# A change to a kernel

A Trainium2 kernel in raw Bass. Each change is traced through the code before it is run; then its result is given, and at the end why.

## The inputs

From the reference program:

~~~python
kernel_name = 'mk_vit_tower_cls_d1_tok_img768_r4_acf3f7'
~~~

The reference program's inputs, by name, type and shape:

~~~text
x: float32 [64, 3, 224, 224]
cls_tok: float32 [1, 1, 192]
L0_tok_ln_gamma: float32 [3840]
L0_tok_ln_beta: float32 [3840]
L0_tok_W: float32 [3840, 192]
L0_tok_b: float32 [192]
L0_attn_W_qkv: float32 [192, 576]
L0_attn_b_qkv: float32 [576]
L0_attn_W_out: float32 [192, 192]
L0_attn_b_out: float32 [192]
L0_ffn_switch_w: float32 [192, 8]
L0_ffn_switch_b: float32 [8]
L0_ffn_w1: float32 [8, 192, 768]
L0_ffn_b1: float32 [8, 768]
L0_ffn_w2: float32 [8, 768, 192]
L0_ffn_b2: float32 [8, 192]
~~~

## The kernel

This version passes the check below. Parts that the changes do not touch are left out, as marked.

~~~python
from contextlib import ExitStack
import concourse.bass as bass
from concourse import mybir
F32, F16, U32 = mybir.dt.float32, mybir.dt.float16, mybir.dt.uint32
ALU, ACT, AX = mybir.AluOpType, mybir.ActivationFunctionType, mybir.AxisListType
P = 128
IMAGES, SIDE, PATCH, CH = 64, 14, 16, 3
PATCHES = SIDE * SIDE
TOK = PATCHES + 1
REST = PATCHES - P
D, HEADS, HD = 192, 12, 16
TERMS = PATCH * PATCH * CH * 5
FULL, EVEN = 97, 96
KP, KT, SHIFTS = 121, 8, 5
GT = 256
EXPERTS, FF = 8, 768
NTOK = IMAGES * TOK
CAP = int(1.25 * NTOK / EXPERTS)
REC = 196
EPS = 1e-5
SCALE = 64.0
NF = D + EXPERTS
W_SW, W_V = 2 * D, 2 * D + EXPERTS
NW = 3 * D + EXPERTS
REST2 = REST + 2
FAR = float(1 << 22)
PT = 2 * P
PAIRS = (NTOK + EXPERTS * (PT - 1)) // PT
REGION = (NTOK // P + 3) * P
# ... lines 30 to 40 stand in the diff
        name, n = s if isinstance(s, tuple) else (s, 1)
# ... lines 42 to 50 stand in the diff
def starts(s):
    return isinstance(s, int) and s < 0
class Sems:
# ... lines 54 to 59 left out
def wait(eng, sem, value):
    if not (isinstance(value, int) and value <= 0):
        eng.wait_ge(sem, value)
def build(nc, xt, wraw, graw, braw, tokb, cls, wqkv, bqkv, wout, bout, wsw, bsw, w1, b1, w2, b2, consts, consts3, out):
    ctx = ExitStack()
    with ctx:
        sb = lambda name, shape, dt=F32: area.enter_context(nc.sbuf_tensor(name, shape, dt))
        area = ctx
        S = Sems(nc, ctx)
        hp = nc.dram_tensor("hp", (IMAGES * PATCHES, D), F32).ap()
        cst = sb("cst", [P, N_CONST])
        ident = cst[:, C_ID:C_ID + P]
# ... lines 72 to 78 stand in the diff
        xsq = sb("xsq", [KP, KT, GT])
        xss = sb("xss", [KP, GT])
        wr = sb("wr", [KP, KT, SHIFTS, D])
# ... lines 82 to 84 left out
        wfs = sb("wfs", [KP, 2, KT, D + 1], F16)
        xs = sb("xs", [KP, 2, KT, GT], F16)
        brow = sb("brow", [P, D])
        brow0 = sb("brow0", [P, D])
        xst = sb("xst", [P, 2, 4, 2])
# ... lines 90 to 96 stand in the diff
        t1 = sb("t1", [P, 2, 4, 256], F16)
        t2 = sb("t2", [P, 2, 256])
        trih = sb("trih", [P, P], F16)
# ... lines 100 to 117 left out
        kms = sb("kms", [P, 2, 6, 256], F16)
        qt = sb("qt", [P, 6, 256], F16)
        q2t = sb("q2t", [P, 6, 256], F16)
        va = sb("va", [P, 2, 2, HEADS, 32])
        pt = sb("pt", [P, 2, HEADS, TOK])
# ... lines 123 to 129 left out
        code = sb("code", [P, 2, 2])
        oh = sb("oh", [P, 2, 2, EXPERTS], F16)
        cum = sb("cum", [P, 2, 2, EXPERTS], F16)
# ... lines 133 to 142 stand in the diff
        early.close()
        area = ctx
        c3 = sb("c3", [P, N_CONST3])
# ... lines 146 to 151 stand in the diff
        sel = sb("sel", [P, P])
        vals = sb("vals", [P, 4, PAIRS])
# ... lines 154 to 166 stand in the diff
        hh = sb("hh", [P, 2, FT * PT], F16)
# ... lines 168 to 183 stand in the diff
        def run_images(eng, step, prepare=None):
            for s in range(-1, 7):
                step(s, s % 2, s // 2)
                if s < 0 and prepare is not None:
                    prepare()
            with eng.Fori(0, (IMAGES - 8) // 2) as i:
                step(2 * i + 7, 1, i + 3)
                step(2 * i + 8, 0, i + 4)
            for s in range(IMAGES - 1, IMAGES + 4):
# ... lines 193 to 203 left out
        def _(sp):
# ... lines 205 to 219 left out
            for at, c, n, w, b in ((0, 0, 2 * D, wqkv, bqkv), (W_V, 2 * D, D, wqkv, bqkv), (W_SW, 0, EXPERTS, wsw, None)):
                sp.dma_start(wstage[:, 0, at:at + n], w[0:P, c:c + n]).then_inc(S["ws_in"], 16)
# ... lines 222 to 257 left out
        def _(pool):
# ... lines 259 to 272 left out
            def step(s, p, half):
                (a, b, m, c, d), (on_a, on_b, on_m, on_c, on_d) = images_of(s)
                def pixels_low():
                    if embeds(s):
                        pool.wait_ge(S["xs_hi"], s + 2)
                        wait(pool, S["embed"], 4 * (s + 1))
                        at = slice(KT // 2, KT)
# ... lines 280 to 341 left out
                def rotated_low(t):
                    if on_b:
                        pool.wait_ge(S["qk_hi"], 2 * b + t + 1)
                        src = qk[:, t, :].rearrange("p (w h r) -> p w h r", w=2, r=HD)
# ... lines 346 to 360 left out
                        pool.tensor_copy(pall[:, 0, :, bass.ds(d, 1)], rec[:, p, :, D + 2:D + 3]).then_inc(S["pall"], 1)
                        pool.tensor_copy(pall[:, 1, :, bass.ds(d, 1)], code[:, 1, :].unsqueeze(2)).then_inc(S["pall"], 1)
# ... lines 363 to 389 left out
        def _(act):
# ... lines 391 to 395 left out
            def embedding_high():
                for k in range(2):
                    at = slice(KT // 2 * k, KT // 2 * (k + 1))
# ... lines 399 to 406 left out
            def step(s, p, half):
# ... lines 408 to 480 left out
                def again(t):
# ... lines 482 to 521 left out
        def _(pe):
# ... lines 523 to 525 left out
            def bias(k):
                pe.wait_ge(S[f"w_in{k}"], 16)
                for n in range(SHIFTS):
                    rows = KP if n == 0 else FULL
                    last = pe.matmul(ps[:, 4, 0:D], gb[0:rows, 1, k, n:n + 1].broadcast_to([rows, P]), wr[0:rows, k, n, :],
# ... lines 531 to 542 left out
            def weights():
                pe.wait_ge(S["ws_in"], 16 * 13)
                for k in range(2):
                    o, at = ps[:, k, 0:NW // 2], slice(NW // 2 * k, NW // 2 * (k + 1))
# ... lines 547 to 575 left out
            def step(s, p, half):
# ... lines 577 to 677 left out
                def maxima(u):
                    if on_m:
                        pe.wait_ge(S["q_cp"], 2 * m + (1 if u < 3 else 2))
                        wait(pe, S["s_max"], 6 * m + u)
                        for q in range(2):
                            for i in range(2):
                                r = slice(64 * i, 64 * i + 64)
                                last = pe.matmul(ps[:, i, q * TOK:(q + 1) * TOK], qt[r, u, q * P:(q + 1) * P], kms[r, p, u, 0:TOK], start=True, stop=True)
# ... lines 686 to 696 left out
                def arrive():
                    if on_a:
# ... lines 699 to 701 left out
                        for t, n in enumerate((P, REST2)):
                            for c, src in enumerate((s1[0:n, t, 0, 0:P], s1[0:n, t, 1, 0:P], s1[0:n, t, 1, P:256], s1[0:n, t, 0, P:256])):
                                last = pe.transpose(half6[:, c, t * P:t * P + n], src, idh[0:n, 0:n])
                        last.then_inc(S["t1_ps"], 1)
                def prefix():
                    if on_d:
# ... lines 708 to 712 left out
                        for t in range(2):
                            o = ps[:, 4, 256 + t * EXPERTS:256 + (t + 1) * EXPERTS]
                            pe.matmul(o, trih[:, :], oh[:, p, t, :], start=True, stop=False)
                            last = pe.matmul(o, oneh[:, :], cum[:, p, t, :], start=False, stop=True)
# ... lines 717 to 754 left out
        def _(dve):
# ... lines 756 to 778 left out
            for k in range(2):
                at = slice(KT // 2 * k, KT // 2 * (k + 1))
                dve.scalar_tensor_tensor(out=wf[:, at, 0:D], in0=ps[0:KP, 7, 0:D].unsqueeze(1).broadcast_to([KP, KT // 2, D]),
                                         scalar=cst[0:KP, C_CENTRE:C_CENTRE + 1], in1=wf[:, at, 0:D], op0=ALU.mult, op1=ALU.add).then_inc(S["prep"], 1)
            for k in range(2):
                at = slice(KT // 2 * k, KT // 2 * (k + 1))
# ... lines 785 to 795 left out
            def weights():
                for n in range(2):
                    at = slice(NW // 2 * n, NW // 2 * (n + 1))
# ... lines 799 to 816 left out
            class Norm:
                def __init__(self, x, i, n, name):
                    self.x, self.i, self.n, self.name = x, i, n, name
                def sums(self):
# ... lines 821 to 827 left out
            def step(s, p, half):
# ... lines 829 to 834 left out
                def pixels_low():
                    if embeds(s) and not starts(s):
                        dve.wait_ge(S["xs_hi"], s + 2)
                        wait(dve, S["embed"], 4 * (s + 1) - 1)
                        at = slice(0, KT // 2)
# ... lines 840 to 893 left out
                def sums(u):
# ... lines 895 to 963 left out
                def added():
                    if on_d:
# ... lines 966 to 968 left out
                        two = ps[:, 5, 0:2 * NF].rearrange("p (t d) -> p t d", t=2)
# ... lines 970 to 1023 left out
        def early_done(eng):
            eng.wait_ge(S["early"], 4)
# ... lines 1026 to 1032 left out
            for s in range(8 + 8 * whole, PAIRS + 4):
                step(s, s % 2, s % 8, s // 8)
        def within(s, back):
# ... lines 1036 to 1063 stand in the diff
            for q in range(2):
                sp.wait_ge(S[f"sc_done{q}"], 16 * IMAGES)
            sp.wait_ge(S["plan"], PLAN["tails"])
            for e in range(EXPERTS):
                end = sp.value_load(tails[0:1, e:e + 1], min_val=0, max_val=DUMMY - PT)
                for t in range(2):
                    sp.dma_start(records[bass.ds(end + t * P, P), :], padrec[:, :]).then_inc(S["tail_out"], 16)
            for e in range(2, EXPERTS):
# ... lines 1072 to 1078 stand in the diff
                    wait(sp, S[f"y_out{r}"], 32 * q)
                    sp.dma_start(xr[:, r, :, :], records[bass.ds(row, PT), :].rearrange("(t p) c -> p t c", p=P)).then_inc(S[f"x4_in{r}"], 16)
            run_tiles(sp, step)
            for r in range(8):
# ... lines 1083 to 1146 stand in the diff
                    carried(pool)
                    for t in range(2):
                        pool.indirect_dma_start(out, bass.IndirectOffsetOnAxis(ap=xr[:, o, t, REC - 1:REC].bitcast(U32), axis=0), orow[:, p, t, :],
                                                None, bounds_check=NTOK - 1, oob_is_err=False).then_inc(S[f"y_out{o}"], 16)
# ... lines 1151 to 1167 stand in the diff
                def gelu(i):
                    act.wait_ge(S["h_ps"], 3 * (s - 2) + 1 + i)
                    wait(act, S["hl"], 3 * (s - 3))
                    act.activation(hf[:, p, 2 * PT * i:2 * PT * (i + 1)], ps[:, 1 + 3 * p + i, :], ACT.Gelu).then_inc(S["hf"], 1)
                def high(i):
                    act.wait_ge(S["hf"], 3 * (s - 2) + 1 + i)
                    wait(act, S["y_ps"], s - 3)
                    act.activation(hh[:, p, 2 * PT * i:2 * PT * (i + 1)], hf[:, p, 2 * PT * i:2 * PT * (i + 1)], ACT.Copy).then_inc(S["hh"], 1)
                if within(s, 2):
                    gelu(0)
                    high(0)
# ... lines 1179 to 1186 stand in the diff
                if within(s, 1):
                    act.wait_ge(S["t4_ps"], s)
                    wait(act, S["h_ps"], 3 * (s - 2))
                    act.activation(xt4[:, 1 - p, :, :], ps[:, 0, :].bitcast(F16).rearrange("p (c n) -> p c n", c=4), ACT.Copy).then_inc(S["xt4"], 1)
                if within(s, 2):
                    gelu(2)
                    high(2)
            run_tiles(act, step)
        @block.tensor
# ... lines 1196 to 1207 stand in the diff
            total(ps[:, 3, 0:1], block_sum, cols["cnt"][:, :], "sums")
            pe.wait_ge(S["plan"], PLAN["ntile"])
            total(ps[:, 3, 1:2], c3[:, K_UPTO:K_UPTO + P], cols["ntile"][:, :], "sums")
            pe.wait_ge(S["plan"], PLAN["onef"])
            pe.wait_ge(S["plan"], PLAN["dn"])
# ... lines 1213 to 1218 stand in the diff
            pe.wait_ge(S["plan"], PLAN["g_cnt"])
            total(ps[:, 3, 2:3], block_sum, cols["cnt"][:, :], "sums")
            pe.wait_ge(S["plan"], PLAN["tied"])
# ... lines 1222 to 1247 stand in the diff
                    wait(pe, S["hf"], 3 * (s - 3))
                    for f in range(FT):
                        for i, (a, w) in enumerate(((0, 0), (0, 1), (1, 0), (2, 2), (3, 3))):
                            last = pe.matmul(ps[:, 1 + 3 * p + f // 2, (f % 2) * PT:(f % 2 + 1) * PT],
                                             w1s[:, bass.ds(e, 1), w * FF + f * P:w * FF + (f + 1) * P], xt4[:, p, a, :],
                                             start=(i == 0), stop=(i == 4))
                        if f % 2 == 1:
                            last.then_inc(S["h_ps"], 1)
                if within(s, 3):
                    e = expert["before"]
                    pe.wait_ge(S["hh"], 3 * (s - 2))
                    pe.wait_ge(S["hl"], 3 * (s - 2))
                    wait(pe, S["fin"], 2 * (s - 3))
                    for t in range(2):
                        y = ps[:, 7, t * D:(t + 1) * D]
                        pe.matmul(y, oneh[:, :], b2s[:, bass.ds(e, 1), :], start=True, stop=False)
                        for f in range(FT):
                            at = f * PT + t * P
                            for i, (a, w) in enumerate(((hh, 0), (hh, 1), (hl, 0))):
                                last = pe.matmul(y, a[:, 1 - p, at:at + P], w2s[:, bass.ds(e, 1), (2 * f + w) * D:(2 * f + w + 1) * D],
                                                 start=False, stop=(f == FT - 1 and i == 2))
                    last.then_inc(S["y_ps"], 1)
# ... lines 1270 to 1304 stand in the diff
            dve.wait_ge(S["sums"], SUMS["tail"])
            dve.tensor_tensor(tails[:, :], ps[:, 4, 0:EXPERTS], c3[:, K_TAIL:K_TAIL + EXPERTS], ALU.add).then_inc(S["plan"], 1)
            dve.wait_ge(S["plan"], PLAN["end"])
            dve.tensor_tensor(C["start"], C["end"], C["ntile"], ALU.subtract).then_inc(S["plan"], 1)
            dve.wait_ge(S["plan"], PLAN["start"])
            dve.tensor_scalar(ended[:, :], iota, C["end"], first, ALU.is_lt, ALU.mult).then_inc(S["plan"], 1)
            dve.scalar_tensor_tensor(out=C["vrow"], in0=C["start"], scalar=-float(PT), in1=c3[:, K_REGION:K_REGION + 1],
                                     op0=ALU.mult, op1=ALU.add).then_inc(S["plan"], 1)
            dve.wait_ge(S["plan"], PLAN["sel_a"])
            dve.scalar_tensor_tensor(out=sel[:, :], in0=iota, scalar=C["start"], in1=ended[:, :], op0=ALU.is_ge, op1=ALU.mult).then_inc(S["plan"], 1)
            dve.wait_ge(S["plan"], PLAN["sel"])
            dve.wait_ge(S["plan"], PLAN["vrow"])
# ... lines 1317 to 1322 stand in the diff
                count(pe_e[:, :], C["cand"], ALU.is_ge, "cnt", "count")
                dve.tensor_scalar(C["stepc"], C["stepc"], 0.5, None, ALU.mult).then_inc(S["halved"], 1)
                dve.wait_ge(S["halved"], 2 * n + 2)
                dve.wait_ge(S["lo"], n + 1)
                dve.tensor_scalar(C["below"], C["lo"], C["stepc"], None, ALU.add).then_inc(S["halved"], 1)
                if n == 1:
                    dve.wait_ge(S["sums"], SUMS["rows"])
                    dve.tensor_scalar(rowt[:, :], table[:, 0, :], float(DUMMY), None, ALU.add).then_inc(S["plan"], 1)
                    dve.tensor_copy(expt[:, :], table[:, 1, :]).then_inc(S["plan"], 1)
                dve.wait_ge(S["sum_ps"], n + 1)
                dve.scalar_tensor_tensor(out=took, in0=ps[:, 2, 0:1], scalar=float(CAP), in1=C["cand"], op0=ALU.is_ge, op1=ALU.mult).then_inc(S["took"], 1)
                dve.wait_ge(S["took"], n + 1)
                dve.wait_ge(S["halved"], 2 * n + 3)
                dve.scalar_tensor_tensor(out=C["cand"], in0=took, scalar=C["stepc"], in1=C["below"], op0=ALU.add, op1=ALU.max).then_inc(S["cand"], 1)
                dve.tensor_tensor(C["lo"], took, C["lo"], ALU.max).then_inc(S["lo"], 1)
# ... lines 1338 to 1347 stand in the diff
            dve.wait_ge(S["plan"], PLAN["room"])
            dve.tensor_tensor(C["lim"], C["room"], ps[:, 4, 8:9], ALU.subtract).then_inc(S["plan"], 1)
            dve.wait_ge(S["plan"], PLAN["lim"])
# ... lines 1351 to 1401 stand in the diff
    c = np.zeros((P, N_CONST3), np.float32)
    e, k = np.arange(P) // 16, np.arange(P) % 16
    same = e[:, None] == e[None]
# ... lines 1405 to 1410 left out
    c[:, K_TAIL:K_TAIL + EXPERTS] = np.arange(EXPERTS) * REGION + np.arange(P)[:, None]
    c[:, K_FIRST] = k == 0
    c[:, K_CODE] = EXPERTS - e
# ... lines 1414 to 1419 stand in the diff
def kernel(x, cls_tok, L0_tok_ln_gamma, L0_tok_ln_beta, L0_tok_W, **others):
    import numpy as np
    import concourse.bacc as bacc
    from concourse.bass_utils import run_bass_kernel_spmd
    xt, wr, gr, br, mult = lay_out(np.asarray(x), np.asarray(L0_tok_ln_gamma), np.asarray(L0_tok_ln_beta), np.asarray(L0_tok_W))
# ... lines 1425 to 1428 left out
    given.update(c=constants(mult), c3=constants3())
# ... lines 1430 to 1438 left out
def layout():
# ... lines 1440 to 1447 left out
    rows, mult = [], np.zeros(KP, np.float32)
# ... lines 1449 to 1457 left out
def lay_out(x, ln_gamma, ln_beta, w):
    import numpy as np
    rows, mult = layout()
# ... lines 1461 to 1496 left out
~~~

## The check

Each version is built for the chip and then run in the instruction-level simulator with its race detector on. The run must end, and the outputs must be finite and agree with the reference within bounds. A version can fail by a data race, a semaphore race, a deadlock, NaN or inf, wrong values, a read of memory that it has not written, or a refusal by the build. The simulator fills memory that was never written with NaN and refuses most reads of bytes that still belong to an earlier tile.

## Change 1, to the kernel above

~~~diff
--- before.py
+++ after.py
@@ -30,11 +30,11 @@
 DUMMY = EXPERTS * REGION
 CHUNK = NTOK // 16
 FT = FF // P
-STEPS = 29
+STEPS, POWERS = 23, 5
 C_ID, C_TRI, C_COS, C_SIN, C_MULT, C_TOKN, C_VALID, C_FAR, C_SLOT, C_IOTA, C_SQUARE, C_CENTRE = 0, 128, 256, 1024, 1792, 1793, 1795, 1797, 1799, 1807, 1815, 1816
 N_CONST = 1817
 K_BLOCK, K_BEFORE, K_UPTO, K_IOTA, K_IOTA256, K_SEL, K_TAIL = 0, 128, 256, 384, 512, 640, 648
-K_FIRST, K_CODE, K_REGION, K_EXPERT, K_PAD, N_CONST3 = 656, 657, 658, 659, 660, 661
+K_FIRST, K_CODE, K_REGION, K_EXPERT, K_PAD, K_POWER, N_CONST3 = 656, 657, 658, 659, 660, 661, 666
 def after(*steps):
     done, total = {}, 0
     for s in steps:
@@ -42,9 +42,10 @@
         total += n
         done[name] = total
     return done
-PLAN = after("onef", "one788", "pe_e", "n_cnt", "n_e", "ntile", "dn", "end", "tails", "start", "sel_a", "vrow", "sel", ("vals", 2), ("rows", 2),
+PLAN = after(("again", 2), "onef", ("pe_e", 2), "b1_lo", "n_cnt", "power0", "power1", "n_e", "ntile", "dn", "power2", "end", "tails", "start", "sel_a", "vrow", "sel", ("vals", 2), "power3", "power4", "flags",
+             ("rows", 2),
              "g_cnt", "tie", "tied", "room", "lim", "cut_cnt", "val_lo", "cut", "vals_all", "tables")
-SUMS = after("n", "end", "tail", "rows", "g", "before", "cut", "table")
+SUMS = after("n", "end", "tail", "rows", "powers", "g", "before", "cut", "table")
 PREP = after("wz", "ones", "near", "std1", "idh", "trih", "code", "mult", *[(f"fold{k}", SHIFTS - 1) for k in range(KT)], "centre0", "centre1", "low0", "low1",
              "brow", "ps7", ("wcent", 4), ("wot", 2), "wst1", "wst3", "wst3b", ("wfold", 2))
 PREP_PS = after("gs", "bw", ("wsum", 2), ("wo_turn", 2), ("wo_sw", 2))
@@ -72,7 +73,9 @@
         idh = sb("idh", [P, P], F16)
         oneh = sb("oneh", [P, P], F16)
         pall = sb("pall", [P, 2, 2, IMAGES])
-        prow = sb("prow", [IMAGES, 2, TOK])
+        rec = sb("rec", [P, 2, 2, REC])
+        idx = sb("idx", [P, 2, 2], U32)
+        again = sb("again", [P, 2, 2, 4, P])
         ps = ctx.enter_context(nc.psum_tensor("ps", [P, 8, 512], F32))
         area = early = ctx.enter_context(ExitStack())
         xb = sb("xb", [KP, 2, KT, GT])
@@ -90,7 +93,6 @@
         mhalf = sb("mhalf", [P, 2])
         hx = sb("hx", [P, 2, 2, D])
         hr = sb("hr", [P, 2, 2, D])
-        rec = sb("rec", [P, 2, 2, REC])
         wstage = sb("wstage", [P, 3, NW])
         wst = sb("wst", [P, 4, NW], F16)
         s1 = sb("s1", [P, 2, 2, 256], F16)
@@ -133,10 +135,9 @@
         sl = sb("sl", [P, 2, EXPERTS])
         sl2 = sb("sl2", [P, 2, EXPERTS])
         slot = sb("slot", [P, 2])
-        idx = sb("idx", [P, 2, 2], U32)
         tokn = sb("tokn", [P, 2])
         records = nc.dram_tensor("records", (DUMMY + PT, REC), F32).ap()
-        pflat = nc.dram_tensor("pflat", (2, IMAGES, TOK), F32).ap()
+        bflat = nc.dram_tensor("bflat", (2, EXPERTS * FF), F16).ap()
         half6 = ps[:, 6, :].bitcast(F16).rearrange("p (s c) -> p s c", c=256)
         half7 = ps[:, 7, :].bitcast(F16).rearrange("p (s c) -> p s c", c=256)
         full7 = ps[:, 7, :].rearrange("p (s c) -> p s c", c=256)
@@ -146,6 +147,8 @@
         onef = sb("onef", [P, P])
         cols = {n: sb(n, [P, 1]) for n in ("cnt", "n_e", "ntile", "end", "start", "vrow", "lo", "stepc", "cand", "below", "room", "lim", "cutc")}
         dn = sb("dn", [P, EXPERTS])
+        powers = sb("powers", [P, POWERS])
+        flags = sb("flags", [P, POWERS])
         tails = sb("tails", [P, EXPERTS], U32)
         padrec = sb("padrec", [P, REC])
         ended = sb("ended", [P, P])
@@ -154,13 +157,15 @@
         rowt = sb("rowt", [P, PAIRS], U32)
         expt = sb("expt", [P, PAIRS], U32)
         tct = sb("tct", [P, 2, PAIRS])
-        f1 = sb("f1", [P, 2, 3, FF])
+        f1 = sb("f1", [P, 2, 2, FF])
+        b1c = sb("b1c", [P, EXPERTS * FF // P])
+        b1s = sb("b1s", [P, 2, EXPERTS * FF // P], F16)
         f2 = sb("f2", [P, 2, FT, D])
         fb2 = sb("fb2", [P, EXPERTS, D])
         w1s = sb("w1s", [P, EXPERTS, 4 * FF], F16)
         w2s = sb("w2s", [P, EXPERTS, FT * 2 * D], F16)
         b2s = sb("b2s", [P, EXPERTS, D], F16)
-        xn4 = sb("xn4", [P, 2, 2, D])
+        xn4 = sb("xn4", [P, 4, 2, D])
         st4 = sb("st4", [P, 2, 2, 2, 256], F16)
         xt4 = sb("xt4", [P, 2, 4, PT], F16)
         hf = sb("hf", [P, 2, FT * PT])
@@ -168,16 +173,13 @@
         hl = sb("hl", [P, 2, FT * PT], F16)
         small = sb("small", [P, 2, 12])
         keepp = sb("keepp", [P, 4, 2, 2])
+        xr = sb("xr", [P, 8, 2, REC])
         area = counting = ctx.enter_context(ExitStack())
-        eb = sb("eb", [P, 2, CHUNK])
         pe_e = sb("pe_e", [P, CHUNK])
         scr = sb("scr", [P, CHUNK])
-        tie = sb("tie", [P, CHUNK])
         tied = sb("tied", [P, CHUNK])
-        one788 = sb("one788", [P, CHUNK])
         counting.close()
         area = ctx
-        xr = sb("xr", [P, 8, 2, REC])
         base = sb("base", [P, 4, 2, D])
         orow = sb("orow", [P, 2, 2, D])
         block = ctx.enter_context(nc.Block())
@@ -1036,28 +1038,27 @@
             return not isinstance(s, int) or 0 <= s - back < PAIRS
         @block.sync
         def _(sp):
-            sp.wait_ge(S["prow"], 6)
-            sp.dma_start(pflat.rearrange("a i n -> i a n"), prow[:, :, :]).then_inc(S["pf_out"], 16)
             early_done(sp)
             sp.dma_start(c3[:, :], consts3).then_inc(S["c3_in"], 16)
-            sp.wait_ge(S["pf_out"], 16)
-            for e in range(EXPERTS):
-                sp.dma_start(eb[16 * e:16 * e + 16, :, :], pflat.rearrange("a i n -> a (i n)").rearrange("a (c n) -> c a n", c=16)).then_inc(S["eb_in"], 16)
-            sp.wait_ge(S["f_zero"], 2)
-            for r in (0, 32):
-                sp.dma_start(fb2[r:r + 1, :, :], b2.rearrange("(a e) d -> a e d", a=1)).then_inc(S["b2_in"], 16)
+            sp.dma_start(b1c[:, :], b1.rearrange("e (a n) -> (e a) n", a=16)).then_inc(S["c3_in"], 16)
             def weights(e):
                 q = e % 2
-                wait(sp, S["f_hi"], 4 * (e - 1))
-                wait(sp, S["f_lo"], 4 * (e - 1))
+                wait(sp, S["f_hi"], 3 * (e - 1))
+                wait(sp, S["f_lo"], 3 * (e - 1))
                 sp.dma_start(f1[:, q, 0, :], w1[e, 0:P, :]).then_inc(S[f"f_in{q}"], 16)
                 for r in (0, 64):
                     sp.dma_start(f1[r:r + 64, q, 1, :], w1[e, P:D, :]).then_inc(S[f"f_in{q}"], 16)
-                for r in (64, 96):
-                    sp.dma_start(f1[r:r + 1, q, 2, :], b1[e:e + 1, :]).then_inc(S[f"f_in{q}"], 16)
                 sp.dma_start(f2[:, q, :, :], w2[e].rearrange("(f p) d -> p f d", p=P)).then_inc(S[f"f_in{q}"], 16)
             weights(0)
             weights(1)
+            sp.wait_ge(S["plan"], PLAN["b1_lo"])
+            sp.dma_start(bflat.rearrange("s (p n) -> p s n", p=P), b1s[:, :, :]).then_inc(S["b1_out"], 16)
+            sp.wait_ge(S["f_zero"], 3)
+            for r in (0, 32):
+                sp.dma_start(fb2[r:r + 1, :, :], b2.rearrange("(a e) d -> a e d", a=1)).then_inc(S["b2_in"], 16)
+            sp.wait_ge(S["b1_out"], 16)
+            for i, r in enumerate((64, 96)):
+                sp.dma_start(w1s[r:r + 1, :, 3 * FF:4 * FF], bflat[i:i + 1, :].rearrange("a (e n) -> a e n", e=EXPERTS)).then_inc(S["b1_back"], 16)
             sp.wait_ge(S["padrec"], 1)
             for t in range(2):
                 sp.dma_start(records[DUMMY + t * P:DUMMY + (t + 1) * P, :], padrec[:, :]).then_inc(S["pad_out"], 16)
@@ -1072,7 +1073,7 @@
                 weights(e)
             sp.wait_ge(S["tail_out"], 32 * EXPERTS)
             sp.wait_ge(S["pad_out"], 32)
-            sp.wait_ge(S["plan"], PLAN["cut_cnt"])
+            sp.wait_ge(S["plan"], PLAN["rows"])
             def step(s, p, r, q):
                 if within(s, 0):
                     row = sp.value_load(rowt[0:1, bass.ds(s, 1)], min_val=0, max_val=DUMMY)
@@ -1083,64 +1084,60 @@
                 sp.wait_ge(S[f"y_out{r}"], 32 * len(range(r, PAIRS, 8)))
         @block.gpsimd
         def _(pool):
-            for q in range(2):
-                pool.wait_ge(S[f"sc_done{q}"], 16 * IMAGES)
             pool.drain().then_inc(S["early"], 1)
             early_done(pool)
-            for a in (f1[:, 0, 2, :], f1[:, 1, 2, :]):
-                pool.memset(a, 0.0).then_inc(S["f_zero1"], 1)
+            pool.memset(padrec[:, :], 0.0).then_inc(S["f_zero"], 1)
             pool.memset(fb2[:, :, :], 0.0).then_inc(S["f_zero"], 1)
-            pool.wait_ge(S["f_zero1"], 2)
-            pool.wait_ge(S["f_zero"], 1)
-            pool.memset(padrec[:, :], 0.0).then_inc(S["f_zero"], 1)
+            pool.wait_ge(S["f_zero"], 2)
+            pool.memset(w1s[64:P, :, 3 * FF:4 * FF], 0.0).then_inc(S["f_zero"], 1)
+            pool.wait_ge(S["f_zero"], 3)
             pool.memset(st4[:, :, :, :, :], 0.0).then_inc(S["st4_zero"], 1)
-            pool.wait_ge(S["f_zero"], 2)
             pool.wait_ge(S["st4_zero"], 1)
             pool.memset(st4[:, :, :, 0, D:256:32].rearrange("p a t c -> p (a t) c"), 1.0).then_inc(S["st4"], 1)
-            pool.wait_ge(S["c3_in"], 16)
+            pool.wait_ge(S["c3_in"], 32)
             pool.tensor_copy(padrec[:, REC - 1:REC].bitcast(U32), c3[:, K_PAD:K_PAD + 1]).then_inc(S["padrec"], 1)
             def lows(e):
                 q = e % 2
-                pool.wait_ge(S["f_hi"], 4 * (e + 1))
+                pool.wait_ge(S["f_hi"], 3 * (e + 1))
                 hi1, hi2 = w1s[:, e, :], w2s[:, e, :].rearrange("p (f s d) -> p f s d", f=FT, s=2)
                 pool.tensor_tensor(hi1[:, FF:2 * FF], f1[:, q, 0, :], hi1[:, 0:FF], ALU.subtract).then_inc(S["f_lo"], 1)
-                pool.wait_ge(S["f_lo"], 4 * e + 1)
+                pool.wait_ge(S["f_lo"], 3 * e + 1)
                 pool.tensor_tensor(hi1[0:64, 3 * FF:4 * FF], f1[0:64, q, 1, :], hi1[0:64, 2 * FF:3 * FF], ALU.subtract).then_inc(S["f_lo"], 1)
-                pool.wait_ge(S["f_lo"], 4 * e + 2)
-                pool.tensor_tensor(hi1[96:P, 3 * FF:4 * FF], f1[96:P, q, 2, :], hi1[96:P, 3 * FF:4 * FF], ALU.subtract).then_inc(S["f_lo"], 1)
-                pool.wait_ge(S["f_lo"], 4 * e + 3)
+                pool.wait_ge(S["f_lo"], 3 * e + 2)
                 pool.tensor_tensor(hi2[:, :, 1, :], f2[:, q, :, :], hi2[:, :, 0, :], ALU.subtract).then_inc(S["f_lo"], 1)
+            pool.wait_ge(S["padrec"], 1)
+            lows(0)
             pool.wait_ge(S["b2_hi"], 1)
-            pool.wait_ge(S["padrec"], 1)
+            pool.wait_ge(S["f_lo"], 3)
             pool.tensor_tensor(b2s[32:64, :, :], fb2[32:64, :, :], b2s[32:64, :, :], ALU.subtract).then_inc(S["b2_lo"], 1)
             pool.wait_ge(S["b2_lo"], 1)
-            lows(0)
             for e in range(1, EXPERTS):
                 lows(e)
             pool.wait_ge(S["plan"], PLAN["tables"])
             def step(s, p, r, q):
-                if within(s, 0):
+                if within(s, 3):
+                    o = (r + 5) % 8
                     two = lambda i: small[:, p, 2 * i:2 * i + 2]
-                    prob, number = xr[:, r, :, D + 2], xr[:, r, :, REC - 1].bitcast(U32)
+                    prob, number = xr[:, o, :, D + 2], xr[:, o, :, REC - 1].bitcast(U32)
                     threshold, last = small[:, p, 0:1], small[:, p, 1:2]
-                    pool.wait_ge(S[f"x4_in{r}"], 16 * (q + 1))
+                    pool.wait_ge(S[f"x4_in{o}"], 16 * (q + 1 if r >= 3 else q))
                     carried(pool)
-                    pool.tensor_copy(two(0), tct[:, :, bass.ds(s, 1)].rearrange("p a n -> p (a n)")).then_inc(S["kept"], 1)
+                    pool.tensor_copy(two(0), tct[:, :, bass.ds(s - 3, 1)].rearrange("p a n -> p (a n)")).then_inc(S["kept"], 1)
                     pool.tensor_copy(two(1), number).then_inc(S["kept"], 1)
-                    pool.wait_ge(S["kept"], 9 * s + 2)
+                    pool.wait_ge(S["kept"], 9 * (s - 3) + 2)
                     carried(pool)
                     pool.tensor_scalar(two(2), prob, threshold, None, ALU.is_equal).then_inc(S["kept"], 1)
                     pool.tensor_scalar(two(3), two(1), last, None, ALU.is_le).then_inc(S["kept"], 1)
                     pool.tensor_scalar(two(4), prob, threshold, None, ALU.is_gt).then_inc(S["kept"], 1)
-                    pool.wait_ge(S["kept"], 9 * s + 4)
+                    pool.wait_ge(S["kept"], 9 * (s - 3) + 4)
                     pool.tensor_tensor(two(5), two(2), two(3), ALU.mult).then_inc(S["kept"], 1)
-                    pool.wait_ge(S["kept"], 9 * s + 6)
+                    pool.wait_ge(S["kept"], 9 * (s - 3) + 6)
                     pool.tensor_tensor(two(1), two(4), two(5), ALU.add).then_inc(S["kept"], 1)
-                    pool.wait_ge(S["kept"], 9 * s + 7)
-                    wait(pool, S["fin"], 2 * (s - 3))
-                    pool.tensor_tensor(keepp[:, r % 4, 0, :], two(1), prob, ALU.mult).then_inc(S["kept"], 1)
-                    pool.wait_ge(S["kept"], 9 * s + 8)
-                    pool.tensor_tensor(keepp[:, r % 4, 1, :], prob, keepp[:, r % 4, 0, :], ALU.subtract).then_inc(S["kept"], 1)
+                    pool.wait_ge(S["kept"], 9 * (s - 3) + 7)
+                    wait(pool, S["fin"], 2 * (s - 6))
+                    pool.tensor_tensor(keepp[:, (r + 1) % 4, 0, :], two(1), prob, ALU.mult).then_inc(S["kept"], 1)
+                    pool.wait_ge(S["kept"], 9 * (s - 3) + 8)
+                    pool.tensor_tensor(keepp[:, (r + 1) % 4, 1, :], prob, keepp[:, (r + 1) % 4, 0, :], ALU.subtract).then_inc(S["kept"], 1)
                 if within(s, 4):
                     o = (r + 4) % 8
                     pool.wait_ge(S["fin"], 2 * (s - 3))
@@ -1151,17 +1148,26 @@
             run_tiles(pool, step)
         @block.scalar
         def _(act):
+            act.wait_ge(S["pall"], 2 * IMAGES)
+            for t in range(2):
+                act.activation(again[:, 1, t, :, :].rearrange("p i (e c) -> p i e c", e=EXPERTS),
+                               pall[:, 1, t, :].rearrange("p (c i) -> p i c", i=4).unsqueeze(2).broadcast_to([P, 4, EXPERTS, 16]), ACT.Copy).then_inc(S["prob"], 1)
             act.drain().then_inc(S["early"], 1)
             early_done(act)
-            act.wait_ge(S["b2_in"], 32)
-            act.activation(b2s[:, :, :], fb2[:, :, :], ACT.Copy).then_inc(S["b2_hi"], 1)
+            for h in range(2):
+                act.wait_ge(S["pt_ps"], 2 * h + 2)
+                act.activation(tied[:, 2 * TOK * h:2 * TOK * (h + 1)], ps[:, h, 0:2 * TOK], ACT.Copy).then_inc(S["prob"], 1)
+            act.wait_ge(S["c3_in"], 32)
+            act.activation(b1s[:, 0, :], b1c[:, :], ACT.Copy).then_inc(S["prob"], 1)
             for e in range(EXPERTS):
                 q = e % 2
-                act.wait_ge(S[f"f_in{q}"], 96 * (e // 2 + 1))
+                if e == 1:
+                    act.wait_ge(S["b2_in"], 32)
+                    act.activation(b2s[:, :, :], fb2[:, :, :], ACT.Copy).then_inc(S["b2_hi"], 1)
+                act.wait_ge(S[f"f_in{q}"], 64 * (e // 2 + 1))
                 hi1, hi2 = w1s[:, e, :], w2s[:, e, :].rearrange("p (f s d) -> p f s d", f=FT, s=2)
                 act.activation(hi1[:, 0:FF], f1[:, q, 0, :], ACT.Copy).then_inc(S["f_hi"], 1)
                 act.activation(hi1[:, 2 * FF:3 * FF], f1[:, q, 1, :], ACT.Copy).then_inc(S["f_hi"], 1)
-                act.activation(hi1[64:P, 3 * FF:4 * FF], f1[64:P, q, 2, :], ACT.Copy).then_inc(S["f_hi"], 1)
                 act.activation(hi2[:, :, 0, :], f2[:, q, :, :], ACT.Copy).then_inc(S["f_hi"], 1)
             act.wait_ge(S["st4"], 1)
             def step(s, p, r, q):
@@ -1179,8 +1185,8 @@
                 if within(s, 0):
                     act.wait_ge(S["xn4"], 2 * (s + 1))
                     wait(act, S["t4_ps"], s - 1)
-                    act.activation(st4[:, p, :, 0, 0:D], xn4[:, p, :, :], ACT.Copy).then_inc(S["x_hi"], 1)
-                    act.activation(st4[:, p, :, 1, D:256], xn4[:, p, :, P:D], ACT.Copy).then_inc(S["x_hi"], 1)
+                    act.activation(st4[:, p, :, 0, 0:D], xn4[:, r % 4, :, :], ACT.Copy).then_inc(S["x_hi"], 1)
+                    act.activation(st4[:, p, :, 1, D:256], xn4[:, r % 4, :, P:D], ACT.Copy).then_inc(S["x_hi"], 1)
                 if within(s, 2):
                     gelu(1)
                     high(1)
@@ -1196,12 +1202,17 @@
         def _(pe):
             pe.wait_ge(S["pall"], 2 * IMAGES)
             pe.wait_ge(S["route"], 12 * IMAGES)
+            pe.drain().then_inc(S["early"], 1)
             for a in range(2):
-                for t in range(2):
-                    pe.transpose(ps[0:IMAGES, a, t * P:(t + 1) * P], pall[:, a, t, :], ident).then_inc(S["pt_ps"], 1)
-            pe.drain().then_inc(S["early"], 1)
+                for i in range(4):
+                    row = ps[:, 6 * a + i // 2, TOK * (i % 2):TOK * (i % 2 + 1)]
+                    of = lambda t, n: again[0:n, a, t, i, :]
+                    pe.wait_ge(S["prob" if a else "plan"], 2)
+                    pe.matmul(row[:, 1:1 + P], of(0, P), ident, start=True, stop=True)
+                    pe.matmul(row[:, 1 + P:TOK], of(1, REST), ident[0:REST, 0:REST], start=True, stop=True)
+                    pe.matmul(row[:, 0:1], of(1, REST + 1), ident[0:REST + 1, REST:REST + 1], start=True, stop=True).then_inc(S["pt_ps"], 1)
             early_done(pe)
-            pe.wait_ge(S["c3_in"], 16)
+            pe.wait_ge(S["c3_in"], 32)
             total = lambda o, w, x, name: pe.matmul(o, w, x, start=True, stop=True).then_inc(S[name], 1)
             block_sum = c3[:, K_BLOCK:K_BLOCK + P]
             pe.wait_ge(S["plan"], PLAN["n_cnt"])
@@ -1213,6 +1224,8 @@
             total(ps[:, 4, 0:EXPERTS], onef[:, :], dn[:, :], "sums")
             pe.wait_ge(S["plan"], PLAN["vals"])
             total(ps[:, 5, 0:2 * PAIRS], onef[:, :], vals[:, 0:2, :].rearrange("p a n -> p (a n)"), "sums")
+            pe.wait_ge(S["plan"], PLAN["power4"])
+            total(ps[:, 4, 9:9 + POWERS], block_sum, powers[:, :], "sums")
             for n in range(STEPS):
                 pe.wait_ge(S["count"], n + 1)
                 total(ps[:, 2, 0:1], block_sum, cols["cnt"][:, :], "sum_ps")
@@ -1222,26 +1235,30 @@
             total(ps[:, 4, 8:9], c3[:, K_BEFORE:K_BEFORE + P], tied[:, CHUNK - 1:CHUNK], "sums")
             pe.wait_ge(S["plan"], PLAN["cut_cnt"])
             total(ps[:, 3, 3:4], block_sum, cols["cutc"][:, :], "sums")
+            expert = {}
+            def turned(s, p):
+                pe.wait_ge(S["x_lo"], s)
+                pe.wait_ge(S["x_hi"], 2 * s)
+                wait(pe, S["xt4"], s - 1)
+                o = ps[:, 0, :].bitcast(F16).rearrange("p (c n) -> p c n", c=4)
+                for t in range(2):
+                    a = st4[:, 1 - p, t, :, :]
+                    for c, src in enumerate((a[:, 0, 0:P], a[:, 1, 0:P], a[:, 1, P:256], a[:, 0, P:256])):
+                        last = pe.transpose(o[:, c, t * P:(t + 1) * P], src, idh[:, :])
+                last.then_inc(S["t4_ps"], 1)
+            turned(1, 1)
             pe.wait_ge(S["plan"], PLAN["vals_all"])
             total(ps[:, 5, 2 * PAIRS:4 * PAIRS], onef[:, :], vals[:, 2:4, :].rearrange("p a n -> p (a n)"), "sums")
-            pe.wait_ge(S["plan"], PLAN["tables"])
-            pe.wait_ge(S["f_hi"], 4 * EXPERTS)
-            pe.wait_ge(S["f_lo"], 4 * EXPERTS)
+            pe.wait_ge(S["plan"], PLAN["rows"])
+            pe.wait_ge(S["f_hi"], 3 * EXPERTS)
+            pe.wait_ge(S["f_lo"], 3 * EXPERTS)
+            pe.wait_ge(S["b1_back"], 32)
             pe.wait_ge(S["b2_lo"], 1)
-            expert = {}
             def step(s, p, r, q):
                 load = lambda n: pe.value_load(expt[0:1, bass.ds(n, 1)], min_val=0, max_val=EXPERTS - 1)
                 expert["before"] = load(s - 3) if r == 0 and within(s, 3) else expert.get("last")
-                if within(s, 1):
-                    pe.wait_ge(S["x_lo"], s)
-                    pe.wait_ge(S["x_hi"], 2 * s)
-                    wait(pe, S["xt4"], s - 1)
-                    o = ps[:, 0, :].bitcast(F16).rearrange("p (c n) -> p c n", c=4)
-                    for t in range(2):
-                        a = st4[:, 1 - p, t, :, :]
-                        for c, src in enumerate((a[:, 0, 0:P], a[:, 1, 0:P], a[:, 1, P:256], a[:, 0, P:256])):
-                            last = pe.transpose(o[:, c, t * P:(t + 1) * P], src, idh[:, :])
-                    last.then_inc(S["t4_ps"], 1)
+                if within(s, 1) and not (isinstance(s, int) and s == 1):
+                    turned(s, p)
                 if within(s, 2):
                     e = expert["last"] = load(s - 2)
                     pe.wait_ge(S["xt4"], s - 1)
@@ -1270,35 +1287,55 @@
             run_tiles(pe, step)
         @block.vector
         def _(dve):
-            for a in range(2):
-                for n, (to, at, length) in enumerate(((1, 0, P), (1 + P, P, REST), (0, P + REST, 1))):
-                    dve.wait_ge(S["pt_ps"], 2 * a + 2)
-                    dve.tensor_copy(prow[:, a, to:to + length], ps[0:IMAGES, a, at:at + length]).then_inc(S["prow"], 1)
+            dve.wait_ge(S["pall"], 2 * IMAGES)
+            for t in range(2):
+                dve.tensor_copy(again[:, 0, t, :, :].rearrange("p i (e c) -> p i e c", e=EXPERTS),
+                                pall[:, 0, t, :].rearrange("p (c i) -> p i c", i=4).unsqueeze(2).broadcast_to([P, 4, EXPERTS, 16])).then_inc(S["plan"], 1)
             dve.drain().then_inc(S["early"], 1)
             early_done(dve)
             dve.memset(onef[:, :], 1.0).then_inc(S["plan"], 1)
-            dve.memset(one788[:, :], 1.0).then_inc(S["plan"], 1)
-            dve.memset(cols["lo"][:, :], 0.0).then_inc(S["lo"], 1)
-            dve.memset(cols["stepc"][:, :], 1.0).then_inc(S["halved"], 1)
-            dve.memset(cols["cand"][:, :], 1.0).then_inc(S["cand"], 1)
             C = {n: c[:, :] for n, c in cols.items()}
             took = ps[:, 6, 0:1]
+            def normed(s, p, r, q):
+                x = xr[:, r, :, :]
+                dve.wait_ge(S[f"x4_in{r}"], 16 * (q + 1))
+                wait(dve, S["x_hi"], 2 * (s - 3))
+                wait(dve, S["x_lo"], s - 3)
+                for t in range(2):
+                    dve.tensor_scalar(xn4[:, r % 4, t, :], x[:, t, 0:D], x[:, t, D:D + 1], x[:, t, D + 1:D + 2], ALU.subtract, ALU.mult).then_inc(S["xn4"], 1)
+            def remainder(s, p, r=None):
+                r = s if r is None else r
+                dve.wait_ge(S["x_hi"], 2 * s + 1)
+                dve.wait_ge(S["xn4"], 2 * (s + 1))
+                wait(dve, S["t4_ps"], s - 1)
+                dve.tensor_tensor(st4[:, p, :, 1, 0:D], xn4[:, r % 4, :, :], st4[:, p, :, 0, 0:D], ALU.subtract).then_inc(S["x_lo"], 1)
             first = c3[:, K_FIRST:K_FIRST + 1]
             iota, iota256 = c3[:, K_IOTA:K_IOTA + P], c3[:, K_IOTA256:K_IOTA256 + P]
-            dve.wait_ge(S["c3_in"], 16)
-            dve.wait_ge(S["eb_in"], 16 * EXPERTS)
-            dve.scalar_tensor_tensor(out=pe_e[:, :], in0=eb[:, 1, :], scalar=c3[:, K_CODE:K_CODE + 1], in1=eb[:, 0, :],
-                                     op0=ALU.is_equal, op1=ALU.mult).then_inc(S["plan"], 1)
+            dve.wait_ge(S["c3_in"], 32)
+            for h in range(2):
+                at = slice(2 * TOK * h, 2 * TOK * (h + 1))
+                dve.wait_ge(S["pt_ps"], 6 + 2 * h)
+                dve.wait_ge(S["prob"], h + 3)
+                dve.scalar_tensor_tensor(out=pe_e[:, at], in0=ps[:, 6 + h, 0:2 * TOK], scalar=c3[:, K_CODE:K_CODE + 1], in1=tied[:, at],
+                                         op0=ALU.is_equal, op1=ALU.mult).then_inc(S["plan"], 1)
+            dve.wait_ge(S["prob"], 5)
+            dve.tensor_tensor(b1s[:, 1, :], b1c[:, :], b1s[:, 0, :], ALU.subtract).then_inc(S["plan"], 1)
             dve.wait_ge(S["plan"], PLAN["pe_e"])
             def count(src, bound, op, acc, name, n=CHUNK):
                 dve.tensor_scalar(scr[:, 0:n], src, bound, None, op, ALU.add, accum_out=C[acc]).then_inc(S[name], 1)
+            def power(j, scratch_read):
+                dve.wait_ge(S["plan"], PLAN[scratch_read])
+                dve.tensor_scalar(scr[:, :], pe_e[:, :], 2.0 ** (j - 4), None, ALU.is_ge, ALU.add, accum_out=powers[:, j:j + 1]).then_inc(S["plan"], 1)
             count(pe_e[:, :], 0.0, ALU.is_gt, "cnt", "plan")
+            power(0, "n_cnt")
+            power(1, "power0")
             dve.wait_ge(S["sums"], SUMS["n"])
             dve.tensor_copy(C["n_e"], ps[:, 3, 0:1]).then_inc(S["plan"], 1)
             dve.wait_ge(S["plan"], PLAN["n_e"])
             dve.wait_ge(S["plan"], PLAN["n_cnt"])
             count(iota256, C["n_e"], ALU.is_lt, "ntile", "plan", P)
             dve.tensor_scalar(dn[:, :], c3[:, K_SEL:K_SEL + EXPERTS], C["n_e"], None, ALU.mult).then_inc(S["plan"], 1)
+            power(2, "ntile")
             dve.wait_ge(S["sums"], SUMS["end"])
             dve.wait_ge(S["plan"], PLAN["ntile"])
             dve.tensor_copy(C["end"], ps[:, 3, 1:2]).then_inc(S["plan"], 1)
@@ -1317,6 +1354,17 @@
             dve.scalar_tensor_tensor(out=vals[:, 0, :], in0=iota256[:, 0:PAIRS], scalar=C["vrow"], in1=sel[:, 0:PAIRS],
                                      op0=ALU.add, op1=ALU.mult).then_inc(S["plan"], 1)
             dve.tensor_scalar(vals[:, 1, :], sel[:, 0:PAIRS], c3[:, K_EXPERT:K_EXPERT + 1], None, ALU.mult).then_inc(S["plan"], 1)
+            power(3, "power2")
+            power(4, "power3")
+            dve.wait_ge(S["sums"], SUMS["powers"])
+            dve.scalar_tensor_tensor(out=flags[:, :], in0=ps[:, 4, 9:9 + POWERS], scalar=float(CAP), in1=c3[:, K_POWER:K_POWER + POWERS],
+                                     op0=ALU.is_ge, op1=ALU.mult).then_inc(S["plan"], 1)
+            dve.wait_ge(S["plan"], PLAN["flags"])
+            dve.tensor_reduce(C["lo"], flags[:, :], AX.X, ALU.add).then_inc(S["lo"], 1)
+            dve.wait_ge(S["lo"], 1)
+            dve.tensor_scalar(C["cand"], C["lo"], 1.5, None, ALU.mult).then_inc(S["cand"], 1)
+            dve.tensor_scalar(C["stepc"], C["lo"], 0.5, None, ALU.mult).then_inc(S["halved"], 1)
+            dve.wait_ge(S["halved"], 1)
             table = ps[:, 5, 0:4 * PAIRS].rearrange("p (a n) -> p a n", a=4)
             for n in range(STEPS):
                 dve.wait_ge(S["cand"], n + 1)
@@ -1338,10 +1386,12 @@
             dve.wait_ge(S["lo"], STEPS + 1)
             dve.wait_ge(S["count"], STEPS)
             count(pe_e[:, :], C["lo"], ALU.is_gt, "cnt", "plan")
-            dve.tensor_scalar(tie[:, :], pe_e[:, :], C["lo"], None, ALU.is_equal).then_inc(S["plan"], 1)
+            dve.wait_ge(S["plan"], PLAN["g_cnt"])
+            dve.tensor_scalar(scr[:, :], pe_e[:, :], C["lo"], None, ALU.is_equal).then_inc(S["plan"], 1)
             dve.wait_ge(S["plan"], PLAN["tie"])
-            dve.wait_ge(S["plan"], PLAN["one788"])
-            dve.tensor_tensor_scan(tied[:, :], one788[:, :], tie[:, :], 0.0, ALU.mult, ALU.add).then_inc(S["plan"], 1)
+            dve.tensor_tensor_scan(tied[:, :], onef[:, 0:1].broadcast_to([P, CHUNK]), scr[:, :], 0.0, ALU.mult, ALU.add).then_inc(S["plan"], 1)
+            dve.wait_ge(S["st4"], 1)
+            normed(0, 0, 0, 0)
             dve.wait_ge(S["sums"], SUMS["g"])
             dve.tensor_scalar(C["room"], ps[:, 3, 2:3], -1.0, float(CAP), ALU.mult, ALU.add).then_inc(S["plan"], 1)
             dve.wait_ge(S["sums"], SUMS["before"])
@@ -1351,51 +1401,47 @@
             dve.wait_ge(S["plan"], PLAN["tied"])
             dve.wait_ge(S["plan"], PLAN["g_cnt"])
             count(tied[:, :], C["lim"], ALU.is_lt, "cutc", "plan")
+            remainder(0, 0)
+            normed(1, 1, 1, 0)
             dve.tensor_scalar(vals[:, 2, :], sel[:, 0:PAIRS], C["lo"], None, ALU.mult).then_inc(S["plan"], 1)
             dve.wait_ge(S["sums"], SUMS["cut"])
             dve.wait_ge(S["plan"], PLAN["cut_cnt"])
             dve.tensor_copy(C["cutc"], ps[:, 3, 3:4]).then_inc(S["plan"], 1)
             dve.wait_ge(S["plan"], PLAN["cut"])
             dve.tensor_scalar(vals[:, 3, :], sel[:, 0:PAIRS], C["cutc"], None, ALU.mult).then_inc(S["plan"], 1)
+            remainder(1, 1)
             dve.wait_ge(S["sums"], SUMS["table"])
             dve.tensor_copy(tct[:, :, :], table[:, 2:4, :]).then_inc(S["plan"], 1)
-            dve.wait_ge(S["st4"], 1)
             def step(s, p, r, q):
                 def low(i):
                     dve.wait_ge(S["hh"], 3 * (s - 2) + 1 + i)
                     wait(dve, S["y_ps"], s - 3)
                     c = slice(2 * PT * i, 2 * PT * (i + 1))
                     dve.tensor_tensor(hl[:, p, c], hf[:, p, c], hh[:, p, c], ALU.subtract).then_inc(S["hl"], 1)
-                x = xr[:, r, :, :]
+                ahead = isinstance(s, int) and s < 2
                 if within(s, 4):
+                    dve.wait_ge(S["based"], 2 * (s - 3))
                     dve.wait_ge(S["y_ps"], s - 3)
                     if not isinstance(s, int) or s >= 6:
                         dve.wait_ge(S[f"y_out{(r + 2) % 8}"], 32 * (q + 1 if r >= 6 else q))
                     for t in range(2):
                         dve.scalar_tensor_tensor(out=orow[:, p, t, :], in0=ps[:, 7, t * D:(t + 1) * D], scalar=keepp[:, r % 4, 0, t:t + 1],
                                                  in1=base[:, r % 4, t, :], op0=ALU.mult, op1=ALU.add).then_inc(S["fin"], 1)
-                if within(s, 0):
-                    dve.wait_ge(S[f"x4_in{r}"], 16 * (q + 1))
-                    wait(dve, S["x_hi"], 2 * (s - 1))
-                    wait(dve, S["x_lo"], s - 1)
-                    for t in range(2):
-                        dve.tensor_scalar(xn4[:, p, t, :], x[:, t, 0:D], x[:, t, D:D + 1], x[:, t, D + 1:D + 2], ALU.subtract, ALU.mult).then_inc(S["xn4"], 1)
+                if within(s, 0) and not ahead:
+                    normed(s, p, r, q)
                 if within(s, 2):
                     low(0)
                     low(1)
-                if within(s, 0):
-                    dve.wait_ge(S["x_hi"], 2 * s + 1)
-                    dve.wait_ge(S["xn4"], 2 * (s + 1))
-                    wait(dve, S["t4_ps"], s - 1)
-                    dve.tensor_tensor(st4[:, p, :, 1, 0:D], xn4[:, p, :, :], st4[:, p, :, 0, 0:D], ALU.subtract).then_inc(S["x_lo"], 1)
+                if within(s, 0) and not ahead:
+                    remainder(s, p, r)
                 if within(s, 2):
                     low(2)
-                if within(s, 0):
-                    dve.wait_ge(S["kept"], 9 * s + 9)
-                    dve.wait_ge(S["xn4"], 2 * (s + 1))
+                if within(s, 3):
+                    x = xr[:, (r + 5) % 8, :, :]
+                    dve.wait_ge(S["kept"], 9 * (s - 3) + 9)
                     for t in range(2):
-                        dve.scalar_tensor_tensor(out=base[:, r % 4, t, :], in0=xn4[:, p, t, :], scalar=keepp[:, r % 4, 1, t:t + 1], in1=x[:, t, 0:D],
-                                                 op0=ALU.mult, op1=ALU.add)
+                        dve.scalar_tensor_tensor(out=base[:, (r + 1) % 4, t, :], in0=xn4[:, (r + 1) % 4, t, :], scalar=keepp[:, (r + 1) % 4, 1, t:t + 1], in1=x[:, t, 0:D],
+                                                 op0=ALU.mult, op1=ALU.add).then_inc(S["based"], 1)
             run_tiles(dve, step)
 def constants3():
     import numpy as np
@@ -1414,6 +1460,7 @@
     c[:, K_REGION] = e * REGION - DUMMY
     c[:, K_EXPERT] = e
     c[:, K_PAD] = FAR
+    c[:, K_POWER:K_POWER + POWERS] = [1 / 16, 1 / 16, 1 / 8, 1 / 4, 1 / 2]
     return c
 _OTHERS = ("L0_tok_b", "cls_tok", "L0_attn_W_qkv", "L0_attn_b_qkv", "L0_attn_W_out", "L0_attn_b_out", "L0_ffn_switch_w",
            "L0_ffn_switch_b", "L0_ffn_w1", "L0_ffn_b1", "L0_ffn_w2", "L0_ffn_b2")
~~~

### Trace

1. Hunks in order.
   - Constants: STEPS goes 29→23, POWERS=5 is new, and c3 gets 5 columns at 661..665.
   - PLAN and SUMS get new names, and "one788" leaves.
   - `prow` goes. `rec` and `idx` leave the early area, and `again` is new. `pflat` becomes `bflat`.
   - `powers`, `flags`, `b1c`, `b1s` are new. f1 loses its third slot and xn4 gets 4 slots. xr moves in front of the counting area, which shrinks to pe_e, scr, tied.
   - SP: b1 goes through DRAM, f_in counts 64 per expert, and xr loads wait for `rows`.
   - Pool: the `sc_done` wait is gone, w1s rows 64.. are memset, and keep flags are computed at `within(s, 3)`.
   - ACT: half of `again`, copies into tied, b1 high part.
   - PE: `again` matmuls into banks 0, 1, 6, 7, a `powers` sum, `turned(1, 1)` early, and step entry after `rows`.
   - DVE: the other half of `again`, pe_e from PSUM, powers and flags, `normed`/`remainder` early, base at `within(s, 3)`.

2. Shapes of the spread. TOK=197, REST=68, CHUNK=788=4·197. Partition 16e+c must hold images 4c..4c+3. `pall...rearrange("p (c i) -> p i c", i=4)` gives again[.., i, 16e+c] = image 4c+i. The matmul with ident puts token t on row column 1+t, the next 68 on 129..196, and partition 68 (the class token) on column 0, as the removed prow copies did. Two images take 394 of 512 columns, inside one bank. Multiplying by one and adding zeros keeps the value. The code must still meet `K_CODE` exactly, and nothing rounds it on the way.

3. Bank order for the spread. PE waits plan≥2 (DVE is past its early work) before banks 0 and 1, and prob≥2 (ACT is past its own) before banks 6 and 7. pt_ps is 2 after bank 0, 4 after bank 1, 6 after bank 6, 8 after bank 7. ACT reads bank 0 at ≥2 and bank 1 at ≥4. DVE reads bank 6 at `6 + 2 * h` = 6 and bank 7 at 8. The increment sits on the last of three matmuls, and the Trainium skill's TensorE page says matmuls complete in program order. No bank is shared by two engines at once.

4. Does the early PE drain release memory that is still used? From it to `early_done(pe)` PE reads only again and ident, both allocated before `early`. ACT writes tied after `early_done(act)`. That use is outside the freed area.

5. Pool no longer waits sc_done before early. Any scatter still in flight would read rec and idx, both now persistent. SP waits both sc_done before the tail writes and xr loads. Of the accesses to `records` on SP, only the pad write `records[DUMMY + t * P:...]` stands before those waits. Region slots end below DUMMY=8·REGION (REGION=12928, NTOK=12608), so the rows are disjoint if invalid tokens take C_FAR. The scatter lines are left out; FAR=2^22 lies past the tensor.

6. Bias path. b1c is [128,48], flat index 48p+n; bflat's `"s (p n) -> p s n"` restores it, and `(e n)` gives 768 per expert. Row 64 gets the high part and row 96 the low, where the old copy and subtract put them. b1s slot 0 is ordered by prob≥5 before the DVE subtract, and b1_lo is waited by SP. The memset of w1s rows 64.. is f_zero=3, waited before the DMAs. In the block `3 * FF:4 * FF` Pool `lows` touches rows 0:64 only, and PE waits b1_back 32. f_in: 1+2+1 DMAs = 64. Counts agree.

7. PLAN counts against code. again 2, onef 3, pe_e 5, b1_lo 6, n_cnt 7, power0 8, power1 9, n_e 10, ntile 11, dn 12, power2 13, end 14. The DVE code issues in that order, then vals, power3, power4, flags, and rows at n=1. Each scr rewrite waits for its predecessor: the ntile count waits n_e=10, which covers power1; loop count 0 follows SUMS powers, which follows power4. PE issues n, end, tail, rows, powers, matching SUMS. Bank 4 columns 9..13 are written after power4, hence after DVE read the tails.

8. Search values. Thresholds 1/16..1 with weights 1/16, 1/16, 1/8, 1/4, 1/2 sum to the largest power met. cand=1.5·lo, stepc=lo/2, and 23 trips test mantissa bits 1..23, down to one ulp. A top probability of eight is at least 1/8, so lo=0 occurs only below CAP=1970 tokens. Then cand=0, took=1·0=0, lo stays 0, as before. Semaphores: lo 1, cand 1, halved 1 at entry; trip 0 reaches halved 2 and 3; trip 22 waits 46 and 47. They meet.

9. Deadlock question: DVE now waits for ACT step 0 inside planning. `normed(0)` needs x4_in0, from SP after tails, the weights of experts 2..7 and rows. Those need f_hi and f_lo from ACT and Pool, which do not wait for late DVE counts. b2_in needs b1_lo, early on DVE. ACT step 0 gives x_hi 2, `remainder(0)` x_lo 1, and PE `turned(1, 1)` sits after the cut sum. ACT step 1 takes xn4 4 and gives x_hi 3, so `remainder(1)` runs and the tables follow. No cycle forms.

10. PE enters its steps without `tables`. Tile 0 (s=2, p=0) writes banks 1..3, whose planning reads end before vals_all. Tile 1 (s=3, p=1) writes banks 4, 5, 6, and bank 5 holds the table that DVE copies to tct. Can the write come first? At s=3 PE runs `turned(3)`, waiting x_lo 3. That increment is `remainder(2)`, issued after the tct copy, and the Trainium skill calls VectorE's queue strict FIFO. It also follows normed(2), so the copy is finished.

11. Ring reuse. xn4 has 4 slots: normed(s) overwrites tile s-4, whose readers are covered by x_hi≥2(s-3), x_lo≥s-3, and based≥2(s-3) in the same step. xr tile s-3 sits in slot (r+5)%8; at r=0 the wait is 16q, at r=3 it is 16(q+1), both right. keepp and base use (r+1)%4, and the reader one step later uses r%4. keepp reuse waits fin 2(s-6), tile s-7. At s=3 kept reaches 9, and DVE waits 9. At the last base step, s=59, tile 56 gives kept 513 and based 114; fin at s=60 waits based 114.

12. Overlap. base and orow lie over pe_e, scr, tied. DVE waited cut_cnt, and PE's read of tied ended before `lim`. xr no longer overlaps them, so loading at `rows` is safe. The scan's ones come from onef, written at plan 3. Tie in scr is waited by `PLAN["tie"]`, and the cut count that overwrites it follows `tied`.

13. Space. Late: w1s+w2s 86016, xr 12544, counting 9456, f1 12288, again 8192, cst 7268; with the rest about 205300 bytes of about 212800. The early total cannot be formed; it grows by about 6.6 KB.

14. Weighing. No fault was found. The riskiest new access is PE writing bank 5 at s=3 against the tct copy, closed by `pe.wait_ge(S["x_lo"], s)` in `turned`. The residue is early-area space and the left-out scatter lines. The forecast is that the version passes.

Verdict before the run: it passes the check (chance of passing: 80 in 100).

### Result

The version passed the check.

## Why change 1 passed

A near version failed with a data race:

~~~text
RaceCondition: Single-core race (core 0)
READ(stepc) without proper synchronization with prior op WRITE(stepc) which is DVE instruction #3284, but this READ is only synchronized with DVE instructions through #3283.
Prior Instruction I-13981 : DVE TensorScalarPtr out=[dt.float32@stepc_set:[[1, 128], [1, 1]]] in=[dt.float32@lo_set:[[1, 128], [1, 1]], 0.5] op0=AluOpType.mult reverse0=False op1=AluOpType.bypass reverse1=False apply_transpose=False is_tensor_scalar_addr=False is_scalar_tensor_tensor=False is_tensor_tensor_scan=False negate_second_output=False  update:S[halved]++1
[cut]
~~~

From that version to this one:

~~~diff
--- before.py
+++ after.py
@@ -1365,4 +1365,5 @@
             dve.tensor_scalar(C["cand"], C["lo"], 1.5, None, ALU.mult).then_inc(S["cand"], 1)
             dve.tensor_scalar(C["stepc"], C["lo"], 0.5, None, ALU.mult).then_inc(S["halved"], 1)
+            dve.wait_ge(S["halved"], 1)
             table = ps[:, 5, 0:4 * PAIRS].rearrange("p (a n) -> p a n", a=4)
             for n in range(STEPS):
@@ -1386,4 +1387,5 @@
             dve.wait_ge(S["count"], STEPS)
             count(pe_e[:, :], C["lo"], ALU.is_gt, "cnt", "plan")
+            dve.wait_ge(S["plan"], PLAN["g_cnt"])
             dve.tensor_scalar(scr[:, :], pe_e[:, :], C["lo"], None, ALU.is_equal).then_inc(S["plan"], 1)
             dve.wait_ge(S["plan"], PLAN["tie"])
@@ -1419,4 +1421,5 @@
                 ahead = isinstance(s, int) and s < 2
                 if within(s, 4):
+                    dve.wait_ge(S["based"], 2 * (s - 3))
                     dve.wait_ge(S["y_ps"], s - 3)
                     if not isinstance(s, int) or s >= 6:
@@ -1439,5 +1442,5 @@
                     for t in range(2):
                         dve.scalar_tensor_tensor(out=base[:, (r + 1) % 4, t, :], in0=xn4[:, (r + 1) % 4, t, :], scalar=keepp[:, (r + 1) % 4, 1, t:t + 1], in1=x[:, t, 0:D],
-                                                 op0=ALU.mult, op1=ALU.add)
+                                                 op0=ALU.mult, op1=ALU.add).then_inc(S["based"], 1)
             run_tiles(dve, step)
 def constants3():
~~~

The easiest place to break was the same-engine chain that seeds the search. DVE writes `C["cand"]`, then `C["stepc"]`, and trip 0 halves `C["stepc"]` in place. Trip 0's own waits cover only the first write: `dve.wait_ge(S["cand"], n + 1)` proves `cand`, issued one instruction before `stepc`. The added `dve.wait_ge(S["halved"], 1)` proves the second. Later trips are covered by `dve.wait_ge(S["halved"], 2 * n + 2)`.

The near version lacked that wait. Its message names the write as I-13981, the multiply of `lo` by 0.5, DVE instruction #3284, while the read is synchronized only through #3283, which is the `cand` write. The reader is cut from the message; in the code the first read of `stepc` after that write is the in-loop halving of trip 0. The repair also added the `g_cnt` wait and the `based` increments and wait, which the message shown does not concern.

The deciding rule comes from the message: program order on DVE does not count as a wait for a written value. The Trainium skill's VectorE page also says the DRAIN does not make a same-engine read-after-write safe, but reports that one intervening DVE op removed the stale read in its measurement. Here the count stands between, so the near version's harm on a chip is unclear and not run.

The other risks hold in the code: bank 5 is rewritten at s=3 only after x_lo reaches 3, and the ring and plan counts agree.

The trace in hindsight. The forecast was right. Steps 7 to 11 decided it: the PLAN and SUMS order, the search counts, the early tiles and the slot reuse all recount correctly. PAIRS is 57, so kept 513 and based 114 are right, and the last trip does wait for 46 and 47.

The gap is in step 8. It gave "halved 1 at entry" and the in-loop waits, but never asked what orders trip 0's read of `stepc`, the very access the near version lost. Step 5 leaned on left-out scatter lines, and step 13 could not form the early total; the pass settles the build's space and shows no race there in the simulator.

To carry over. When a loop's starting values change from early constants to values computed just before it, check each value read in the first trip against a wait that covers its own write; a wait on a neighbour issued one instruction earlier does not.
